# A change to a kernel

A Trainium2 kernel in raw Bass. Each change is traced through the code before it is run; then its result is given, and at the end why.

## The inputs

From the reference program:

~~~python
kernel_name = 'mk_prb_d2_jaxref_r8_84cf0d'
~~~

The reference program's inputs, by name, type and shape:

~~~text
L0_attn_x: float32 [8, 256, 128]
L0_attn_Wq: float32 [128, 128]
L0_attn_Wk: float32 [128, 128]
L0_attn_Wv: float32 [128, 128]
L0_attn_Wo: float32 [128, 128]
L0_attn_bo: float32 [128]
L0_attn_planes_T: float32 [8, 32]
L0_attn_protos_T: float32 [4, 16]
L0_attn_logit_temp: float32 []
L0_ffn_router_w: float32 [128, 8]
L0_ffn_router_b: float32 [8]
L0_ffn_w1: float32 [8, 128, 1024]
L0_ffn_b1: float32 [8, 1024]
L0_ffn_w2: float32 [8, 512, 128]
L0_ffn_b2: float32 [8, 128]
L1_attn_W_q: float32 [128, 128]
L1_attn_W_k: float32 [128, 128]
L1_attn_W_v: float32 [128, 128]
L1_attn_W_b: float32 [128, 4]
L1_attn_conv_w_q: float32 [128, 4]
L1_attn_conv_w_k: float32 [128, 4]
L1_attn_conv_w_v: float32 [128, 4]
L1_attn_fir_short_w: float32 [4, 32, 3]
L1_attn_fir_long_w: float32 [4, 32, 31]
L1_attn_W_fuse1: float32 [512, 256]
L1_attn_b_fuse1: float32 [256]
L1_attn_W_fuse2: float32 [256, 16]
L1_attn_b_fuse2: float32 [16]
L1_attn_others_log_tau: float32 [4]
L1_attn_norm_w: float32 [32]
L1_attn_W_o: float32 [128, 128]
L1_ffn_router_kernel_DE: float32 [128, 8]
L1_ffn_kernel_gating_EDF: float32 [8, 128, 256]
L1_ffn_kernel_up_EDF: float32 [8, 128, 256]
L1_ffn_kernel_down_EFD: float32 [8, 256, 128]
~~~

## The kernel

This version passes the check below. Parts that the changes do not touch are left out, as marked.

~~~python
import numpy as np
import concourse.bass as bass
from concourse import mybir
from contextlib import ExitStack
F32 = mybir.dt.float32
BF16 = mybir.dt.bfloat16
I32 = mybir.dt.int32
ALU = mybir.AluOpType
ACT = mybir.ActivationFunctionType
AX = mybir.AxisListType.X
NT = 16
NB = 8
T = 2048
EPS = 1e-5
NTL = (23, 39)
NWT = 4
ROW = 144
NXR = 10
GATES = ((0, 2), (2, 4), (4, 6), (6, 7), (7, 8))
NG = len(GATES)
ISQ8 = 1.0 / float(np.sqrt(np.float32(8.0)))
class Waits:
    def __init__(self, e):
        self.e = e
        self.past = {}
    def wait_ge(self, event, more=None):
        sem, value = event if more is None else (event, more)
        if value > self.past.get(id(sem), 0):
            self.past[id(sem)] = value
            self.e.wait_ge(sem, value)
    def wait_all(self, events):
        for event in events:
            self.wait_ge(event)
class Count:
    def __init__(self, sem):
        self.sem = sem
        self.n = 0
    def after(self, instruction):
        instruction.then_inc(self.sem, 1)
        self.n += 1
        return (self.sem, self.n)
    @property
    def last(self):
        return (self.sem, self.n)
class Fills:
    def __init__(self, filled, drained):
        self.filled, self.drained = filled, drained
        self.count = [0] * 8
        self.holder = [None] * 8
        self.of, self.before = {}, {}
    def plan(self, step, *banks):
        k = banks[0]
        self.count[k] += 1
        self.of[step] = (k, self.count[k])
        self.before[step] = {self.holder[b]: 0 for b in banks if self.holder[b] is not None}
        for b in banks:
            self.holder[b] = step
    def bank(self, step):
        return self.of[step][0]
    def free(self, step):
        return [self.empty(s) for s in self.before[step]]
    def full(self, step):
        k, n = self.of[step]
        return (self.filled[k], n)
    def empty(self, step):
        k, n = self.of[step]
        return (self.drained[k], n)
def weighted(steps, weight, others):
    total = sum(weight(s) for s in steps)
    res, seen, k = [], 0.0, 0
    for s in steps:
        res.append(s)
        seen += weight(s)
        while k < len(others) and (k + 1) * total <= seen * len(others) + 1e-9 * total:
            res.append(others[k])
            k += 1
    return res + others[k:]
def pipelined(steps, n):
    lags = [lag for _, lag in steps]
    return [(name, m - lag) for m in range(n + max(lags)) for name, lag in steps if 0 <= m - lag < n]
LATE = {'DVE1': {'bias': 1, 'av': 2},
 'ACT1': {'exp': 3, 'y0': 0}}
ROUND = [('lmm', 0, 0), ('bucket', 1), ('exp', 0, 0), ('sc', 1, 0), ('turn', 1), ('lmm', 0, 1), ('proj', -1), ('kv', 0), ('sc', 1, 1), ('exp', 0, 1),
        ('mt', 1), ('q', 0, 0), ('fin', 0, 0), ('pair', 1, 0), ('pair', 1, 1), ('fin', 0, 1), ('av', 1, 0), ('av', 1, 1), ('q', 0, 1), ('half', 1, 0),
        ('half', 1, 1), ('norm', 1)]
SHARE = {'lmm': 1, 'proj': 4, 'turn': 0.6, 'av': 0.3, 'kv': 4, 'fin': 0.6, 'exp': 4, 'sc': 2.5, 'q': 1, 'bucket': 0.3}
LAST = [('back0', 15), ('back0', 0), ('bucket',), ('wc',), ('sc', 0), ('back0', 8), ('back0', 7), ('back0', 2), ('sc', 1), ('turn',), ('back0', 3),
# ... lines 88 to 90 left out
TWO_PE = """
# ... lines 92 to 107 left out
TWO_DVE = """
# ... lines 109 to 118 left out
TWO_ACT = """
# ... lines 120 to 130 left out
TWO_POOL = """
# ... lines 132 to 137 left out
TWO_SP = """
# ... lines 139 to 142 left out
PLAN = {'lags0': (4, 3, 2),
 'ffn0': (('lmm', 1, 0), ('bucket', 7))}
def late(order, places):
    return [s for _, _, s in sorted((i + places.get(s[0], 0) + 0.5 * (s[0] in places), i, s) for i, s in enumerate(order))]
def order_one():
    attn = [("proj", 0)]
    for a in range(NB + 1):
        for name, back, *rest in ROUND:
            b = a - back
            if 0 <= b < NB and (name != "q" or b % 2 == 0):
                attn.append((name, b // 2 if name == "q" else b, *rest))
            if a == 0 and (name, *rest) == ("lmm", 0):
                attn += [("ds", 0)]
            elif a == 0 and name == "kv":
                attn += [("experts", 0)] + [("scatter", n) for n in range(12)]
            elif a == 0 and (name, *rest) == ("q", 1):
                attn += [("bias",)]
            elif a == 0 and (name, *rest) == ("fin", 0):
                attn += [("scatter", n) for n in range(12, NT)]
    ffn = pipelined(tuple(zip(("y0", "g0", "h0"), PLAN["lags0"])) + (("x0", 0),), NTL[0])
    lo, mid, hi = attn.index(PLAN["ffn0"][0]) + 1, attn.index(PLAN["ffn0"][1]), attn.index(("bucket", NB - 1))
    last = [(s[0], NB - 1) + s[1:] if s[0] in ("bucket", "turn", "sc", "mt", "pair", "av", "half", "norm") else s for s in LAST]
    return attn[:lo] + weighted(attn[lo:mid], lambda s: SHARE.get(s[0], 1), ffn) + [("diag",)] + attn[mid:hi] + last
class Pool:
    def __init__(self, units):
        self.units = {u: -1 for u in units}
    def take(self, at, until, n):
        order = sorted(self.units, key=lambda u: (max(self.units[u], -1), u))[:n]
        assert all(self.units[u] < at for u in order), (at, self.units)
        for u in order:
            self.units[u] = until
        return order
def steps(text):
    return [tuple(int(x) if x.isdigit() else x for x in word.split("@")[0].split(".")) for word in text.split()]
def banks_of(text):
    return [[int(x) for x in word.split("@")[1]] if "@" in word else [] for word in text.split()]
def plan_banks(psum, one, two):
    psum.plan(("wp",), 5)
# ... lines 181 to 185 left out
    def small(step, s):
        psum.plan(step, *single.take(at[s], at[s], 1)[0])
# ... lines 188 to 209 left out
    for s, banks in zip(steps(two), banks_of(two)):
# ... lines 211 to 213 left out
        elif s[0] == "ha":
            psum.plan(("hid",) + s[1:], *banks)
        elif s[0] == "fl" and s[2] == 0:
            psum.plan(s[:2], *banks)
        elif banks:
            psum.plan(s, *banks)
def build(nc, io, out):
    ctx = ExitStack()
    with ctx:
        def sem(name):
            return ctx.enter_context(nc.semaphore(name))
        def sb(name, shape, dt=F32):
            return ctx.enter_context(nc.sbuf_tensor(name, shape, dt))
        ONE = order_one()
        ps = ctx.enter_context(nc.psum_tensor("ps", [128, 4096], F32))
        psum = Fills([sem(f"filled{i}") for i in range(8)], [sem(f"drained{i}") for i in range(8)])
        plan_banks(psum, ONE, TWO_PE)
        def bank(step):
            return ps[:, 512 * psum.bank(step):512 * psum.bank(step) + 512]
        def unit(step):
            return ps[:, 512 * psum.bank(step):512 * psum.bank(step) + 1024]
        def first_done(J):
            return psum.full(("f0a", J) if J < NTL[0] else ("g1", J - NTL[0]))
        def s_full(step):
            return psum.filled[psum.bank(step)]
        def s_empty(step):
            return psum.drained[psum.bank(step)]
        X = sb("X", [128, NT, 128])
        XT = sb("XT", [128, NB, 259])
# ... lines 243 to 252 left out
        BIGN = 45526
        BIG = sb("BIG", [128, BIGN])
        cursor, scur = [0], [0]
        def take(n):
            a = cursor[0]
            cursor[0] += n
            assert cursor[0] <= BIGN, cursor
            return BIG[:, a:a + n]
        def tiny(n):
            a = scur[0]
            scur[0] += n
            assert scur[0] <= 1885
            return small[:, a:a + n]
# ... lines 266 to 277 left out
        SS = [take(512) for _ in range(2)]
        XS = [take(128) for _ in range(4)]
        XsT = [take(128) for _ in range(2)]
        YS = [take(128) for _ in range(3)]
        WTf = take(1024 * NWT)
        WT = [WTf[:, 1024 * k:1024 * k + 1024] for k in range(NWT)]
        YA = WTf.rearrange("p (k n d) -> p k n d", k=2, n=NT)
        ZR = take(512)
# ... lines 286 to 303 left out
        QT = take(2 * T).rearrange("p (u t) -> p u t", u=2)
        KV = take(NT * 256).rearrange("p (n c) -> p n c", n=NT)
        TH = take(1024).rearrange("p (g t) -> p g t", g=4)
        P = [take(2048) for _ in range(3)]
        YB = P[1].rearrange("p (n d) -> p n d", n=NT)
# ... lines 309 to 311 left out
        BV = [take(16 * 9 + 24) for _ in range(2)]
        bz = [take(512).rearrange("p (u q s) -> p u q s", u=2, q=2) for _ in range(2)]
        EX = take(4096)
        ET = [EX[:, 1024 * k:1024 * k + 1024] for k in range(4)]
        AT, ATT = b12w[:, 0:256], b12w[:, 256:512]
        Wproj = take(512)
        XN0 = EX[:, 2048:4096].rearrange("p (n d) -> p n d", n=NT)
        cursor[0] = shared
        take(4 * 512)
        VPf = take(8 * 287)
        VP = VPf.rearrange("p (b t) -> p b t", b=8)
        DC = VPf[:, 0:512].rearrange("p (k n) -> p k n", k=4)
        Vh = take(2048)
        WC = Vh[:, 0:512].rearrange("p (k n) -> p k n", k=4)
        XN1 = take(NT * ROW).rearrange("p (n d) -> p n d", n=NT)
        VBh = XN1.rearrange("p n d -> p (n d)")[:, 0:2048]
        KQT = take(4096)
        KNh = take(2048)
        LT = take(2048)
        TT = take(2048)
        early = cursor[0]
        STK = [take(4 * 574).rearrange("p (i x) -> p i x", i=4) for _ in range(2)]
        TMP = take(2048)
        FS, FL, DEL = take(2048), take(2048), take(2048)
        S2, U2 = (take(256).rearrange("p (b k) -> p b k", b=8) for _ in range(2))
        XR = [take(ROW) for _ in range(NXR)]
        LG = take(1024).rearrange("p (i g n) -> p i g n", i=4, g=8)
        SG = take(128).rearrange("p (i n) -> p i n", i=4)
        cursor[0] = early
        HID = take(4096).rearrange("p (m t) -> p m t", m=2)
# ... lines 342 to 346 left out
        Ykq = {1: kbT, 0: qnT}
        st6 = tiny(96).rearrange("p (n k) -> p n k", n=NT)
        mv = tiny(32).rearrange("p (n k) -> p n k", n=NT)
        rs, isc, mhalf = tiny(16), tiny(2), tiny(4)
        lg, oh, oh2, oh1 = (tiny(128).rearrange("p (n e) -> p n e", n=NT) for _ in range(4))
        l2 = oh
        mx8, m8b, m2 = tiny(16), tiny(16), tiny(16)
        pos, posi, exi, exf = tiny(32), tiny(32).bitcast(I32), tiny(40).bitcast(I32), tiny(40)
        MX = [tiny(64) for _ in range(2)]
        zzf, zo = tiny(256), tiny(32)
        zz, mixed = [zzf[:, 0:128], zzf[:, 128:256]], zzf[:, 0:144]
        ex8, gap = mixed[:, 0:128].rearrange("p (n e) -> p n e", n=NT), mixed[:, 128:144]
        own_rows, one_row = tiny(2), tiny(2)
        M16 = [tiny(16) for _ in range(2)]
# ... lines 361 to 364 left out
        ssq, rn, be, upd = tiny(64), tiny(64), tiny(64), tiny(64)
# ... lines 366 to 369 left out
        def v3(a):
            return a.rearrange("p (c k) -> p c k", k=32)
        def c4(a):
            return a.rearrange("p (b n k) -> p b n k", b=8, n=8)
        def fv(a):
            return a.rearrange("p (b t) -> p b t", b=8)
        def b4(a):
            return a.rearrange("p (b k) -> p b k", b=4)
        def bc_last(ap, n):
            return ap.rearrange("p (n o) -> p n o", o=1).to_broadcast([128, ap.shape[1], n])
        def bc_mid(ap, n):
            return ap.rearrange("p (o e) -> p o e", o=1).to_broadcast([128, n, ap.shape[1]])
        def last4(ap, n):
            return ap.rearrange("p b (n o) -> p b n o", o=1).to_broadcast([128, 8, ap.shape[2], n])
        def tokens(n):
            o = 3 + 128 * (n % 2)
            return XT[:, n // 2, o:o + 128]
        def part(a, m):
            lo, hi = GATES[m]
            return fv(a)[:, :, 32 * lo:32 * hi]
        def part4(a, m):
            lo, hi = GATES[m]
            return c4(a)[:, :, lo:hi, :]
        def wide(m):
            return 256 * (GATES[m][1] - GATES[m][0])
# ... lines 395 to 399 left out
        rows1 = nc.dram_tensor("rows1", (128 * NTL[1], ROW), F32, kind="Internal").ap()
        home1 = nc.dram_tensor("home1", (2 * T + 128 * NTL[1], 128), F32, kind="Internal").ap()
        XSd, YSd = [io["xs0"], rows1], [io["ys0"], home1]
        outf = out.rearrange("(n p) d -> p n d", p=128)
        def gate_views(m):
            lo, hi = GATES[m]
            lv = LGv[:, :, lo:hi, :]
            return lv, lv[:, :, :, 0:3], [lv[:, :, :, 8 + k] for k in range(4)]
        def blocks(i, w):
            v = DEL[:, 32 * i:32 * i + 1]
            return bass.AP(v.tensor, v.offset, [list(v.ap[0]), [528, 2], [1024, 2], [1, w]])
        d_x = [sem(f"d_x{c}") for c in range(4)]
        d_wp, d_c, d_wa, d_w0, d_w1, d_w3 = (sem("d_" + n) for n in ("wp", "c", "wa", "w0", "w1", "w3"))
        WP_ALL, C_ALL, WA_ALL, W0_ALL, W1_ALL, W3_ALL = 48, 16, 48, 64, 16 * 8, 16 * 18
        d_zero = [sem(f"d_zero{i}") for i in range(2)]
        ZERO_ALL = [16 * 6, 16 * NTL[1]]
        d_scat = [sem(f"d_scatter{i}") for i in range(2)]
        SCAT_ALL = [16 * 16, 16 * 16]
        d_first = [sem(f"d_first{i}") for i in range(2)]
        d_xs = [sem(f"d_xs{k}") for k in range(4)]
        d_xr = [sem(f"d_xr{k}") for k in range(NXR)]
        d_wt = [sem(f"d_wt{k}") for k in range(NWT)]
        wt_count, wt_here = [0] * NWT, {}
        for J in range(sum(NTL)):
            wt_count[J % NWT] += 16 if J < NTL[0] else 32
            wt_here[J] = (d_wt[J % NWT], wt_count[J % NWT])
        d_w2 = [sem(f"d_w2{k}") for k in range(4)]
        d_ys = [sem(f"d_ys{k}") for k in range(3)]
        d_ya = [[[sem(f"d_ya{u}{c}{k}") for k in range(2)] for c in range(2)] for u in range(2)]
        d_back = [sem(f"d_back{b}") for b in range(NB)]
        d_out = sem("d_out")
        d_stack = [sem(f"d_stack{k}") for k in range(2)]
        d_home = [sem(f"d_home{k}") for k in range(3)]
        def row_stored(J):
            k, j = J % 3, J - NTL[0]
            return (d_ys[k], 16 * (J // 3 + 1)) if j < 0 else (d_home[k], 16 * (j // 3 + 1))
        def ys_stored(L):
            return [row_stored(NTL[0] + NTL[1] * L - 1 - k) for k in range(3)]
# ... lines 438 to 463 left out
        def _(e):
# ... lines 465 to 468 left out
            def clear():
                rows = XSd[0].rearrange("(n p) d -> p n d", p=128)
                w.wait_ge(pool_made, ZERO)
                for n in range(0, NTL[0], 4):
                    k = min(4, NTL[0] - n)
                    e.dma_start(rows[:, n:n + k, :], ZR[:, 0:128 * k].rearrange("p (n d) -> p n d", n=k)).then_inc(d_zero[0], 16)
            def prepare(lo, hi):
                w.wait_ge(blank_ready, 3)
                for n in range(lo, hi):
                    e.dma_start(XSd[1][128 * n:128 * n + 128, :], blank[:, n, :]).then_inc(d_zero[1], 16)
# ... lines 479 to 509 left out
            def weights(L, j):
                J = j + NTL[0] * L
                w.wait_ge(ex_ready, L + 1)
                if J >= NWT:
                    w.wait_ge(first_done(J - NWT))
                x = expert[J] = e.value_load(exi[0:1, j:j + 1], min_val=0, max_val=7)
                for o, n, name in ((0, 1024, "w1"),) if L == 0 else ((0, 256, "wg"), (256, 256, "wu")):
                    e.dma_start(WT[J % NWT][:, o:o + n], io[name][bass.ds(x, 1), :, :].rearrange("e p n -> p (e n)")).then_inc(d_wt[J % NWT], 16)
            def second(L, j):
                J = j + NTL[0] * L
                if J >= 4:
                    w.wait_ge(psum.full(("y0", J - 4) if J - 4 < NTL[0] else ("y1", J - 4 - NTL[0])))
                n = 2 if L else 4
                e.dma_start(W2T[J % 4][:, 0:128 * n].rearrange("p (j n) -> p j n", j=n),
                            io["wd" if L else "w2"][bass.ds(expert[J], 1), :, :].rearrange("e (j p) n -> p (e j) n", p=128)).then_inc(d_w2[J % 4], 16)
            def fetch(L, j):
                weights(L, j)
                J = j + NTL[0] * L
                if L == 0:
                    w.wait_ge(d_scat[0], SCAT_ALL[0])
                    if J >= 4:
                        w.wait_ge(psum.full(("h0", J - 4)))
                    e.dma_start(XS[J % 4], XSd[0][128 * j:128 * j + 128, :]).then_inc(d_xs[J % 4], 16)
                if j > L:
                    second(L, j - L - 1)
                if j == NTL[L] - 1:
                    for i in range(j - L, j + 1):
                        second(L, i)
            def store(j):
                w.wait_ge(psum.empty(("y0", j)))
                e.dma_start(YSd[0][128 * j:128 * j + 128, :], YS[j % 3]).then_inc(d_ys[j % 3], 16)
            for s in ONE:
                if s[0] == "x0":
                    fetch(0, s[1])
                    prepare(min(2 * s[1], NTL[1]), min(2 * s[1] + 2, NTL[1]))
# ... lines 545 to 571 left out
        def _(e):
            w = Waits(e)
            def layernorm(name, c, base):
                step = (name, c)
                for j in range(4):
                    w.wait_ge(xn_ready, base + 4 * c + j + 1)
                    if j == 0:
                        w.wait_all(psum.free(step))
                    src = (XN1 if base else XN0)[:, 4 * c + j, 0:128]
                    t = e.transpose(bank(step)[:, 128 * j:128 * j + 128], src, ident[:, :])
                t.then_inc(s_full(step), 1)
            def router(L, weights, name, chunks):
                step = ("rt", L)
                if L == 0:
                    w.wait_ge(d_wa, WA_ALL)
                for c in chunks:
                    if c == 0:
                        w.wait_all(psum.free(step))
                    w.wait_ge(psum.empty((name, c)))
                    for i in range(4 * c, 4 * c + 4):
                        t = e.matmul(bank(step)[:, 8 * i:8 * i + 8], tokens(i), weights, start=True, stop=True)
                if c == 3:
                    t.then_inc(s_full(step), 1)
            def dispatch(L):
                step = ("ds", L)
                w.wait_ge(pool_made, UT)
                w.wait_all(psum.free(step))
                w.wait_ge(oh_ready, L + 1)
                e.matmul(bank(step)[:, 0:128], UTb[:, :], OHb[:, :], start=True, stop=True)
                e.matmul(bank(step)[:, 128:256], onesb[:, :], OHb[:, :], start=True, stop=True).then_inc(s_full(step), 1)
# ... lines 602 to 606 left out
            def project(s):
                b = s[1]
                w.wait_ge(psum.empty(("wp",)))
                w.wait_ge(psum.empty(("ln0", b // 2)))
                for gg in range(2):
                    step = s + (gg,)
                    w.wait_all(psum.free(step))
                    for h in range(2):
                        g = 2 * gg + h
                        t = e.matmul(bank(step)[:, 256 * h:256 * h + 256], Wproj[:, 128 * g:128 * g + 128],
                                     XT[:, b, 3:259], start=True, stop=True)
                    t.then_inc(s_full(step), 1)
# ... lines 619 to 624 left out
            for s in ONE[1:]:
# ... lines 626 to 640 left out
                elif k == "lmm":
# ... lines 642 to 645 left out
                    for g in range(4):
                        w.wait_ge(psum.empty(("proj", b, g // 2)))
                        for q in range(4):
                            r, step = slice(32 * q, 32 * q + 32), s + (q // 2,)
                            o = 512 * (q % 2) + 128 * g
                            t = e.matmul(unit(step)[:, o:o + 128], TH[r, g, 128 * i:128 * i + 128], PBd[r, :], start=True, stop=True)
                            if g == 3 and q % 2:
                                t.then_inc(s_full(step), 1)
                elif k == "bucket":
# ... lines 655 to 671 left out
                elif k == "sc":
# ... lines 673 to 676 left out
                    for u in range(2):
                        w.wait_ge(psum.empty(("q", b // 2, u)))
                        for j in range(4):
                            r, step = slice(32 * j, 32 * j + 32), s + (j // 2,)
                            o = 512 * (j % 2) + 256 * u
                            t = e.matmul(unit(step)[:, o:o + 256], QT[r, u, 256 * b + 128 * i:256 * b + 128 * i + 128],
                                         bz[b % 2][r, u, :, :], start=True, stop=True)
                            if u and j % 2:
                                t.then_inc(s_full(step), 1)
                elif k == "mt":
# ... lines 687 to 694 left out
                elif k == "pair":
# ... lines 696 to 699 left out
                    for p in range(2):
                        for j in range(4):
                            r, step = slice(32 * j, 32 * j + 32), s + (j // 2,)
                            o = 512 * (j % 2) + 256 * p
                            t = e.matmul(unit(step)[:, o:o + 256], bz[b % 2][r, u, p, :], QT[r, u, 256 * b:256 * b + 256], start=True, stop=True)
                            if p and j % 2:
                                t.then_inc(s_full(step), 1)
                elif k == "av":
# ... lines 708 to 779 left out
            def hidden(m, j):
                for c in range(4):
                    w.wait_ge(psum.empty(("fl", c)))
                    w.wait_ge(psum.empty(("fs", c)))
                step = ("hid", m, j)
                w.wait_all(psum.free(step))
                lo, hi = GATES[m]
                for r, src in enumerate((XT[:, :, 3 + 32 * lo:3 + 32 * hi], part(FS, m), part(FL, m))):
                    e.matmul(bank(step)[:, 0:wide(m)], wf1[:, r, 128 * j:128 * j + 128], src, start=(r == 0), stop=False)
            def products(step, u, parts, n):
                for b in range(4):
                    for h in range(4):
                        r = slice(32 * h, 32 * h + 32)
                        for k, (lhs, rhs) in enumerate(parts):
                            t = e.matmul(bank(step)[r, 32 * b:32 * b + 32], c4(lhs)[r, 4 * u + b, n, :], rhs[r, 4 * u + b, :],
                                         start=(k == 0), stop=(k == len(parts) - 1))
                t.then_inc(s_full(step), 1)
            for s in steps(TWO_PE):
# ... lines 798 to 800 left out
                elif k == "pj":
                    _, v, c = s
                    w.wait_all(psum.free(s))
                    if v == 2:
                        w.wait_ge(psum.empty(("wc",)))
                        for j in range(4):
                            t = e.matmul(bank(s)[:, :], WC[:, j, :], XT[:, 2 * c:2 * c + 2, j:j + 256], start=(j == 0), stop=(j == 3))
                    else:
                        t = e.matmul(bank(s)[:, :], wqkv1[:, v, :], XT[:, 2 * c:2 * c + 2, 3:259], start=True, stop=True)
                    t.then_inc(s_full(s), 1)
# ... lines 811 to 871 left out
                elif k == "r1":
                    _, n, u = s
                    if n:
                        w.wait_ge(psum.empty(("r0", n, u)))
                    else:
                        w.wait_ge(vb_ready, 1)
                        for g in range(4 * u, 4 * u + 4):
                            w.wait_ge(psum.empty(("bo", g)))
                    w.wait_all(psum.free(s))
                    products(s, u, [(TT, Rr if n else c4(VBh)[:, :, 0, :])], n)
                elif k == "rs":
                    _, n, u = s
# ... lines 884 to 886 left out
                elif k == "ro":
# ... lines 888 to 891 left out
                    w.wait_all(psum.free(s))
                    products(s, u, ([(qnT, St[n % 2])] if n else []) + [(LT, Ut[n % 2])], n)
                elif k == "ha":
                    hidden(s[1], s[2])
# ... lines 896 to 906 left out
                elif k == "fin":
                    _, u, c = s
                    w.wait_ge(ot_ready, NG if u else 2)
                    w.wait_ge(scaled_ready, 1)
                    w.wait_all(psum.free(s))
# ... lines 912 to 930 left out
                elif k == "y1":
                    j = s[1]
                    J = NTL[0] + j
# ... lines 934 to 940 left out
        def _(e):
# ... lines 942 to 944 left out
            def settle():
                w.wait_ge(own.last)
            def to_heads(dst, src):
                return e.transpose(dst, src)
            def moments(c):
                for i in range(4 * c, 4 * c + 4):
                    st = own.after(e.bn_stats(st6[:, i, :], X[:, i, :]))
                w.wait_ge(st)
                for i in range(4 * c, 4 * c + 4):
                    own.after(e.bn_aggr(mv[:, i, :], st6[:, i, :]))
                settle()
                e.tensor_scalar(rs[:, 4 * c:4 * c + 4], mv[:, 4 * c:4 * c + 4, 1], EPS, None, ALU.add).then_inc(moments_ready, 1)
            def normalise(XN, c):
                for i in range(4 * c, 4 * c + 4):
                    e.tensor_scalar(XN[:, i, 0:128], X[:, i, :], mv[:, i, 0:1], rs[:, i:i + 1], ALU.subtract, ALU.mult).then_inc(xn_ready, 1)
            def first_max(src, m, dst):
                own.after(e.tensor_reduce(m, src, AX, ALU.max))
                settle()
                own.after(e.tensor_tensor(dst, src, bc_last(m, 8), ALU.is_equal))
                settle()
                own.after(e.tensor_tensor(dst, dst, bc_mid(wdesc, NT), ALU.mult))
                settle()
                own.after(e.tensor_reduce(m8b, dst, AX, ALU.max))
                settle()
                own.after(e.tensor_tensor(dst, dst, bc_last(m8b, 8), ALU.is_equal))
                settle()
            def count(L, masks):
                OHe = KV1[:, 0:128]
                if L == 0:
                    own.after(e.tensor_copy(en(OHe), masks[0]))
                else:
                    own.after(e.tensor_tensor(en(OHe), masks[0], masks[1], ALU.add))
                settle()
                e.tensor_copy(OHb[:, :], OHe).then_inc(oh_ready, 1)
            def dispatch(L, masks):
# ... lines 980 to 1000 left out
                for k, m in enumerate(masks):
# ... lines 1002 to 1004 left out
                    settle()
                e.tensor_copy(posi[:, 0:16 * len(masks)], pos[:, 0:16 * len(masks)]).then_inc(pos_ready, 1)
            def experts(L):
                ntl = NTL[L]
                CM, end = KV1[:, 384:768], exf[:, 8:16]
                v = CM[:, 0:8 * ntl].rearrange("p (j e) -> p j e", e=8)
                own.after(e.tensor_tensor(v, bc_mid(end, ntl), bc_last(jio[:, 0:ntl], 8), ALU.is_le))
                settle()
                own.after(e.tensor_reduce(exf[:, 0:ntl], v, AX, ALU.add))
                settle()
                own.after(e.tensor_scalar(exf[:, 0:ntl], exf[:, 0:ntl], 7.0, None, ALU.min))
                settle()
                e.tensor_copy(exi[:, 0:ntl], exf[:, 0:ntl])
                e.tensor_scalar(ohT[:, 0:ntl], exf[:, 0:ntl], cst[:, 256:257], None, ALU.is_equal).then_inc(ex_ready, 1)
# ... lines 1019 to 1045 left out
            w.wait_ge(psum.full(step))
            e.tensor_tensor(lg, bank(step)[:, 0:128].rearrange("p (n e) -> p n e", n=NT), bc_mid(rb_b, NT), ALU.add).then_inc(s_empty(step), 1)
            w.wait_ge(d_c, C_ALL)
            w.wait_ge(psum.empty(step))
            first_max(lg, mx8, oh)
            count(0, [oh])
            for s in late(ONE, LATE["DVE1"]):
# ... lines 1053 to 1074 left out
                elif k == "fin":
# ... lines 1076 to 1082 left out
                    if b:
                        inverse.then_inc(rz_ready, 1)
                    else:
                        own.after(inverse)
                        settle()
# ... lines 1088 to 1160 left out
                elif k == "mom":
                    c = s[1]
                    for b in (2 * c, 2 * c + 1):
                        w.wait_ge(d_back[b], 32)
                        w.wait_ge(psum.empty(("wo", b)))
                    x = X[:, 4 * c:4 * c + 4, :]
# ... lines 1167 to 1169 left out
                elif k == "ln1":
                    c = s[1]
                    w.wait_ge(rstd_ready, 4 + c + 1)
                    normalise(XN1, c)
            w.wait_ge(itau_exp, 1)
            own.after(e.reciprocal(itau, itau))
# ... lines 1176 to 1178 left out
            w.wait_ge(psum.full(step))
            e.tensor_copy(lg, bank(step)[:, 0:128].rearrange("p (n e) -> p n e", n=NT)).then_inc(s_empty(step), 1)
            w.wait_ge(psum.empty(step))
            first_max(lg, mx8, oh1)
# ... lines 1183 to 1206 left out
            for s in steps(TWO_DVE):
# ... lines 1208 to 1211 left out
                elif k == "cv":
# ... lines 1213 to 1217 left out
                    for back in (1, 2, 3):
                        tap = y[:, :, back:256]
                        t = e.scalar_tensor_tensor(tap, x[:, :, 0:256 - back], cw[:, v, 3 - back:4 - back], tap, ALU.mult, ALU.add)
                        if back < 3:
                            own.after(t)
                            settle()
                        else:
                            t.then_inc(s_empty(step), 1)
                elif k == "lh":
# ... lines 1227 to 1263 left out
                elif k == "kt":
# ... lines 1265 to 1267 left out
                    settle()
                    to_heads(*((kbT[:, h], KBh[:, h]) if s[1] else (knT[:, h], KNh[:, h]))).then_inc(kq_ready[u], 1)
                elif k == "qq":
                    w.wait_ge(q_square, 2)
# ... lines 1272 to 1330 left out
                elif k == "rs":
# ... lines 1332 to 1334 left out
                    if n:
                        w.wait_ge(psum.full(("ro", n - 1, u)))
                        w.wait_ge(psum.empty(("rs", n - 1, u)))
                        e.tensor_tensor(new, old, b4(bank(s)[:, 0:128]), ALU.add).then_inc(s_empty(s), 1)
                    else:
                        e.tensor_copy(new, b4(bank(s)[:, 0:128])).then_inc(s_empty(s), 1)
                elif k == "ro":
# ... lines 1342 to 1431 left out
                elif k == "nt":
# ... lines 1433 to 1435 left out
                    if m < 3:
                        w.wait_ge(rms_ready, m + 1)
                    else:
                        w.wait_ge(root_ready, m - 2)
                        own.after(e.reciprocal(q1, q1))
# ... lines 1441 to 1456 left out
                elif k == "g1":
                    j = s[1]
                    J = NTL[0] + j
# ... lines 1460 to 1471 left out
        def _(e):
# ... lines 1473 to 1480 left out
            def transposed(step, c):
                w.wait_ge(psum.full(step))
                e.activation(XT[:, 2 * c:2 * c + 2, 3:259], bank(step).rearrange("p (b t) -> p b t", b=2), ACT.Copy).then_inc(s_empty(step), 1)
            def sorted_in(s, J):
                w.wait_ge(psum.full(s))
                if J >= 2:
                    j = J - 2
                    w.wait_ge(first_done(j))
                e.activation(XsT[J % 2], bank(s)[:, 0:128], ACT.Copy).then_inc(s_empty(s), 1)
            def tanh(s):
                b = s[1]
                for gg in range(2):
                    step = s + (gg,)
                    w.wait_ge(psum.full(step))
                    if b:
                        w.wait_ge(psum.full(("lmm", b - 1, 1, 1)))
                    e.activation(TH[:, 2 * gg:2 * gg + 2, :], bank(step)[:, :].rearrange("p (g t) -> p g t", g=2), ACT.Tanh).then_inc(s_empty(step), 1)
# ... lines 1498 to 1506 left out
            for s in late(ONE[1:], LATE["ACT1"]):
# ... lines 1508 to 1525 left out
                    x = bank(s).rearrange("p (u q s) -> p u q s", u=2, q=2)
                    for q in range(2):
                        t = e.activation(bz[b % 2][:, :, q, :], x[:, :, q, :], ACT.Identity, scale=own_rows[:, q:q + 1], bias=one_row[:, q:q + 1])
                    t.then_inc(bz_ready, 1)
                    if b:
                        w.wait_ge(psum.full(("turn", b - 1)))
                    e.activation(EVb, bank(s), ACT.Copy).then_inc(s_empty(s), 1)
                elif k == "pair":
                    _, b, u = s
                    for v in range(2):
                        step = s + (v,)
                        w.wait_ge(psum.full(step))
                        if b:
                            w.wait_ge(psum.full(("av", b - 1, u)))
                        elif u:
                            w.wait_ge(d_scat[0], SCAT_ALL[0])
                            w.wait_ge(psum.full(("ln0", 3)))
                        e.activation(ET[2 * u + v], unit(step), ACT.Exp, scale=ISQ8).then_inc(s_empty(step), 1)
                elif k == "av":
                    _, b, u = s
                    w.wait_ge(psum.full(s))
                    if b:
                        w.wait_ge(psum.full(("half", b - 1, u)))
                    e.activation(EVa[u], bank(s), ACT.Copy).then_inc(s_empty(s), 1)
                elif k == "norm":
                    w.wait_ge(psum.full(s))
                    if s[1]:
                        w.wait_ge(psum.full(("wo", s[1] - 1)))
                    e.activation(ATT, bank(s)[:, 0:256], ACT.Copy).then_inc(s_empty(s), 1)
                elif k == "h0":
                    sorted_in(s, s[1])
# ... lines 1557 to 1577 left out
            for s in steps(TWO_ACT):
                k = s[0]
                if k == "pj":
# ... lines 1581 to 1583 left out
                    if v == 2:
                        e.activation(VP[:, 2 * c:2 * c + 2, 31:287], x, ACT.Silu).then_inc(s_empty(s), 1)
                    else:
                        e.activation(fv(Ykq[v])[:, 2 * c:2 * c + 2, :], x, ACT.Copy, scale=cw[:, v, 3:4]).then_inc(newest[v], 1)
                elif k == "sl":
# ... lines 1589 to 1606 left out
                elif k in ("fl", "fs"):
                    c = s[1]
                    w.wait_ge(psum.full(s))
                    w.wait_ge(q_norm, 1)
                    e.activation((FS if k == "fs" else FL)[:, 512 * c:512 * c + 512], bank(s), ACT.Copy).then_inc(s_empty(s), 1)
                elif k == "beta":
                    w.wait_ge(psum.empty(("beta", 3)))
# ... lines 1614 to 1626 left out
                elif k == "px":
                    e.activation(zzf[:, 200 + s[1]:201 + s[1]], one_col, ACT.Sqrt if s[1] else ACT.Exp)
                elif k == "pr":
                    m = s[1]
                    lv, p3, q = gate_views(m)
                    w.wait_ge(gate_v, 2 * m + 1)
                    e.activation(q[0], lv[:, :, :, 3], ACT.Tanh, scale=0.5).then_inc(gate_tanh, 1)
                    w.wait_ge(gate_v, 2 * m + 2)
                    e.activation(p3, p3, ACT.Exp).then_inc(gate_exp, 1)
                elif k == "nm":
                    m = s[1]
                    w.wait_ge(sum_ready, m + 1)
                    e.activation(part4(FLh, m), part4(DEL, m), ACT.Square).then_inc(square_ready, 1)
                elif k == "nr":
                    m = s[1]
                    q1 = gate_views(m)[2][0]
                    w.wait_ge(var_ready, m + 1)
                    e.activation(q1, q1, ACT.Sqrt).then_inc(root_ready, 1)
                elif k == "x1":
                    j = s[1]
                    J = NTL[0] + j
                    w.wait_ge(d_scat[1], SCAT_ALL[1])
                    if j >= NXR:
                        w.wait_ge(psum.full(("h1", j - NXR)))
                        w.wait_ge(row_stored(J - NXR))
                    e.dma_start(XR[j % NXR], XSd[1][128 * j:128 * j + 128, :]).then_inc(d_xr[j % NXR], 16)
                elif k == "h1":
                    sorted_in(s, NTL[0] + s[1])
                elif k == "g1":
                    j = s[1]
                    J = NTL[0] + j
                    w.wait_ge(psum.full(s))
                    if j >= 2:
                        w.wait_ge(psum.empty(("g1", j - 2)))
                    e.activation(TH2[J % 2][:, 0:256], bank(s)[:, 0:256], ACT.Silu).then_inc(gate1_ready, 1)
                elif k == "y1":
                    j = s[1]
                    J = NTL[0] + j
# ... lines 1665 to 1672 left out
        def _(e):
# ... lines 1674 to 1679 left out
            def rstd(c, n):
                sl = slice(4 * c, 4 * c + 4)
                w.wait_ge(pool_made, 2)
                w.wait_ge(moments_ready, n)
                e.tensor_tensor(rs[:, sl], rs[:, sl], mhalf, ALU.pow).then_inc(rstd_ready, 1)
# ... lines 1685 to 1714 left out
                part.after(e.tensor_copy(bpart, x))
                w.wait_ge(part.last)
                part.after(e.tensor_tensor(rest, bpart, thirds[0:96, j:j + 1].to_broadcast([96, 384]), ALU.mult))
                w.wait_ge(part.last)
                part.after(e.tensor_tensor(x, x, rest, ALU.subtract))
                w.wait_ge(part.last)
            w.wait_ge(pool_made, B120)
            e.tensor_copy(b12[0:96, :], x).then_inc(bias_ready, 1)
            def scatter(L, k, n, xn, done):
                e.indirect_dma_start(XSd[L], bass.IndirectOffsetOnAxis(ap=posi[:, 16 * k + n:16 * k + n + 1], axis=0),
                                     xn[:, n, :], None).then_inc(done, 16)
            def name_rows(k, lo, hi):
                e.tensor_copy(XN1[:, lo:hi, 128:129].bitcast(I32),
                              ids[:, 16 * k + lo:16 * k + hi].rearrange("p (n o) -> p n o", o=1)).then_inc(ids_ready, 1)
                e.tensor_copy(XN1[:, lo:hi, 129:130], share[k][:, lo:hi].rearrange("p (n o) -> p n o", o=1)).then_inc(ids_ready, 1)
            for s in ONE:
                k = s[0]
                if k == "fin":
                    _, b, i = s
                    n = 2 * b + i
                    if b:
                        v = P[n % 3].rearrange("p (l r) -> p l r", r=16)
                        w.wait_ge(rz_ready, n - 1)
                        e.tensor_tensor(v, v, bc_last(zz[i], 16), ALU.mult).then_inc(p_ready, 1)
                elif k == "scatter":
                    w.wait_ge(pos_ready, 1)
                    w.wait_ge(xn_ready, 16)
                    w.wait_ge(d_zero[0], ZERO_ALL[0])
                    scatter(0, 0, s[1], XN0, d_scat[0])
                elif k == "mom":
                    rstd(s[1], 4 + s[1] + 1)
                elif k == "back0":
                    n = s[1]
                    w.wait_all(ys_stored(0))
                    w.wait_ge(psum.full(("bucket", NB - 2)))
                    e.indirect_dma_start(YB[:, n, :], None, YSd[0], bass.IndirectOffsetOnAxis(ap=posi[:, n:n + 1], axis=0)).then_inc(d_back[n // 2], 16)
            w.wait_ge(psum.empty(("ln1", 3)))
            w.wait_ge(psum.full(("wc",)))
            e.memset(VP[:, :, 0:31], 0.0).then_inc(pad_ready, 1)
            e.memset(XN1[:, :, 128:ROW], 0.0).then_inc(ids_ready, 1)
            w.wait_ge(ids_ready, 1)
            w.wait_ge(share_ready, 1)
            name_rows(0, 0, NT)
            for s in steps(TWO_POOL):
                k = s[0]
                if k == "scatter1":
                    kk, n = s[1] // NT, s[1] % NT
                    w.wait_ge(pos_ready, 2)
                    w.wait_ge(d_zero[1], ZERO_ALL[1])
                    if kk and n % 8 == 0:
                        w.wait_ge(d_first[n // 8], 16 * 8)
                        name_rows(1, n, n + 8)
                    w.wait_ge(ids_ready, 3 + 2 * kk * (n // 8 + 1))
                    scatter(1, kk, n, XN1, d_scat[1] if kk else d_first[n // 8])
                elif k == "qq":
                    w.wait_ge(q_norm, 1)
                    e.tensor_tensor(qrn, qss, mhalf[:, 0:1].to_broadcast([128, 64]), ALU.pow).then_inc(q_norm, 1)
                elif k == "vh":
                    w.wait_ge(beta_ready, 1)
                    w.wait_ge(vh_ready, 1)
                    w.wait_ge(d_scat[1], SCAT_ALL[1])
                    e.tensor_tensor(v3(VBh), v3(Vh), bc_last(be, 32), ALU.mult).then_inc(vb_ready, 1)
                elif k == "clear":
                    w.wait_ge(ssq_ready, 2)
                    e.memset(TMP, 0.0).then_inc(m_zero, 1)
                elif k == "cb":
                    m = s[1]
                    w.wait_ge(gate_ready, m + 1)
                    w.wait_ge(filters_turned, 2 * m + 2)
                    fl = part4(FLh, m)
                    e.tensor_tensor(fl, fl, last4(gate_views(m)[0][:, :, :, 1], 32), ALU.mult).then_inc(long_done, 1)
                    w.wait_ge(vb_ready, 1)
                    vh = part4(Vh, m)
                    e.tensor_tensor(vh, vh, last4(gate_views(m)[2][3], 32), ALU.mult).then_inc(skip_done, 1)
                elif k == "nm":
                    m = s[1]
# ... lines 1791 to 1794 left out
                elif k == "y1":
                    j = s[1]
                    J = NTL[0] + j
# ... lines 1798 to 1800 left out
def kernel(**inputs):
# ... lines 1802 to 1829 left out
    a["b12"] = _np.tile(_np.concatenate([g["L0_ffn_b1"], g["L0_ffn_b2"]], axis=1), (3, 1))
# ... lines 1831 to 1837 left out
    a["nw"] = _np.tile(g["L1_attn_norm_w"], 4).reshape(128, 1)
# ... lines 1839 to 1867 left out
    for name, v in a.items():
        v = _np.ascontiguousarray(v)
        arrays[f"in_{name}"] = v
        io[name] = nc.dram_tensor(f"in_{name}", v.shape, _mybir.dt.from_np(v.dtype), kind="ExternalInput").ap()
    for name, n in (("xs0", 23), ("ys0", 23), ("xs1", 39), ("ys1", 39)):
        io[name] = nc.dram_tensor(name, (128 * n, 128), _mybir.dt.float32, kind="Internal").ap()
    out = nc.dram_tensor("out_0", (2048, 128), _mybir.dt.float32, kind="ExternalOutput").ap()
# ... lines 1875 to 1878 left out
~~~

## The check

Each version is built for the chip and then run in the instruction-level simulator with its race detector on. The run must end, and the outputs must be finite and agree with the reference within bounds. A version can fail by a data race, a semaphore race, a deadlock, NaN or inf, wrong values, a read of memory that it has not written, or a refusal by the build. The simulator fills memory that was never written with NaN and refuses most reads of bytes that still belong to an earlier tile.

## Change 1, to the kernel above

~~~diff
--- before.py
+++ after.py
@@ -1727,6 +1727,7 @@
                 e.tensor_copy(XN1[:, lo:hi, 128:129].bitcast(I32),
                               ids[:, 16 * k + lo:16 * k + hi].rearrange("p (n o) -> p n o", o=1)).then_inc(ids_ready, 1)
                 e.tensor_copy(XN1[:, lo:hi, 129:130], share[k][:, lo:hi].rearrange("p (n o) -> p n o", o=1)).then_inc(ids_ready, 1)
+            begun = []
             for s in ONE:
                 k = s[0]
                 if k == "fin":
@@ -1747,6 +1748,10 @@
                     n = s[1]
                     w.wait_all(ys_stored(0))
                     w.wait_ge(psum.full(("bucket", NB - 2)))
+                    if len(begun) >= 3:
+                        m = begun[-3]
+                        w.wait_ge(d_back[m // 2], 16 * sum(x // 2 == m // 2 for x in begun[:-2]))
+                    begun.append(n)
                     e.indirect_dma_start(YB[:, n, :], None, YSd[0], bass.IndirectOffsetOnAxis(ap=posi[:, n:n + 1], axis=0)).then_inc(d_back[n // 2], 16)
             w.wait_ge(psum.empty(("ln1", 3)))
             w.wait_ge(psum.full(("wc",)))
@@ -1765,6 +1770,9 @@
                         w.wait_ge(d_first[n // 8], 16 * 8)
                         name_rows(1, n, n + 8)
                     w.wait_ge(ids_ready, 3 + 2 * kk * (n // 8 + 1))
+                    if s[1] >= 3:
+                        m = s[1] - 3
+                        w.wait_ge(*((d_scat[1], 16 * (m - 15)) if m >= NT else (d_first[m // 8], 16 * (m % 8 + 1))))
                     scatter(1, kk, n, XN1, d_scat[1] if kk else d_first[n // 8])
                 elif k == "qq":
                     w.wait_ge(q_norm, 1)
~~~

### Trace

1. Diff by hunk.
 - Hunk 1: adds the Python list `begun` before Pool's `for s in ONE` loop. No instruction.
 - Hunk 2: in `back0`, from the fourth gather on, adds a Pool wait on `d_back[m // 2]`, where m is the third-last gather begun. It touches the `d_back` semaphores. The gather into `YB[:, n, :]` is unchanged.
 - Hunk 3: in `scatter1`, from index 3 on, adds a Pool wait on `d_first[m // 8]` or `d_scat[1]` with m = `s[1] - 3`. The scatter into `XSd[1]` is unchanged.

2. Build and names. `begun` is defined in the same function before its use. `w.wait_ge(event, more)` accepts `(sem, value)`, and `*(...)` unpacks one such pair. `Waits.past` drops a wait for a value above 0 only where an equal or larger value was already waited for. No tile, operand or space changes, so nothing here is for the build to refuse.

3. Can hunk 2 hang? m was appended by an earlier trip, and the requested count covers only members of `begun[:-2]`, all issued earlier on this queue. Their increments come from DMA completion and need no later Pool instruction. The value is 16 or 32, and two gathers feed each `d_back[b]`. The consumer's `w.wait_ge(d_back[b], 32)` agrees with that. No hang.

4. Hunk 2 by hand, with the printed order 15, 0, 8, 7, 2, 3.
 - n=7: `begun` = [15, 0, 8], m=15, wait `d_back[7]` >= 16. Gather 14 is not issued, so only gather 15 can fill it.
 - n=2: `begun` = [15, 0, 8, 7], m=0, wait `d_back[0]` >= 16. Gather 1 is not issued. Clean.
 - n=3: m=8, wait `d_back[4]` >= 16. Gather 9 is not issued. Clean.
 - The next gather, call it x (its place is in the left-out tail of `LAST`): `begun` = [15, 0, 8, 7, 2, 3], m=7, wait on `d_back[3]`.
 - The one after x: `begun` = [15, 0, 8, 7, 2, 3, x], m=2, `begun[:-2]` = [15, 0, 8, 7, 2]. The count for pair 1 is 1, so the wait is `d_back[1]` >= 16.

5. Which increments can meet that last wait? Gather 2 and gather 3 both carry `.then_inc(d_back[n // 2], 16)` on `d_back[1]`. Gather 3 was issued after waiting only for gather 8's semaphore, and nothing waited for gather 2 before it. Both may be in flight. The Trainium skill's DMA page states that SWDGE posts a +1 from each of 16 engines, that two in-flight DMAs sharing one semaphore can mix their counts, and that two DMAs on the same queue are not ordered in completion. So 16 can be reached by gather 3 alone or by a mixture. The original used only the total, 32, on this semaphore, which is unambiguous. The suspicion stands: different increments can meet the new wait.

6. Hunk 3 by hand, taking `scatter1` indices in ascending order (the text of `TWO_POOL` is left out).
 - s[1]=3: m=0, wait `d_first[0]` >= 16. Scatters 0, 1 and 2 all increment `d_first[0]`, and none has been waited for. Three producers can meet 16.
 - s[1]=10: m=7, wait `d_first[0]` >= 128. This is the full total and is clean.
 - s[1]=11: m=8, wait `d_first[1]` >= 16 with 8, 9 and 10 outstanding. Same ambiguity.
 - s[1]=19: m=16, wait `d_scat[1]` >= 16 with 16, 17 and 18 outstanding.
 - s[1]=31: m=28, wait `d_scat[1]` >= 208 while 29 and 30 may be outstanding.
 The original waits use complete totals: `16 * 8` for each `d_first` and `SCAT_ALL[1]` = 256.

7. Do data depend on the early passage? The added waits only throttle. Readers of `YB` still need 32, `name_rows(1, ...)` still needs 128, and `x1` still needs 256. The memory ordering of the passing code is not weakened, so neither a data race nor wrong values follows. Later increments still add up to the same totals.

8. Weighing. The build and the termination look sound, and the values would be right. The new waits ask for a partial count of semaphores that several unordered gathers or scatters raise at once. The first such wait is `d_back[1]` >= 16 with gathers 2 and 3 outstanding; the scatter waits repeat the fault. A detector that checks which increments can satisfy a wait should report this on any schedule. The forecast is a semaphore race.

Verdict before the run: it fails with a semaphore race (chance of passing: 10 in 100).

### Result

The version failed with a semaphore race.

~~~text
SemaphoreRace: Pool (I-9078) waits for semaphore $166 d_back1 >= 16, which can be met by Pool (I-9067) (incremented it to 16) and also by Pool (I-9071) (incremented it to 32): on hardware the wait may pass after either.
~~~

## Trying a fix

Steps 4 and 5 found it: I-9078 is the `d_back[1]` >= 16 wait; I-9067 and I-9071 are gathers 2 and 3, raising $166 to 16 and 32. Step 6's scatter waits repeat the slip. Each throttle wait must count every increment already issued on its semaphore.

~~~diff
--- before.py
+++ after.py
@@ -1751,5 +1751,5 @@
                     if len(begun) >= 3:
                         m = begun[-3]
-                        w.wait_ge(d_back[m // 2], 16 * sum(x // 2 == m // 2 for x in begun[:-2]))
+                        w.wait_ge(d_back[m // 2], 16 * sum(x // 2 == m // 2 for x in begun))
                     begun.append(n)
                     e.indirect_dma_start(YB[:, n, :], None, YSd[0], bass.IndirectOffsetOnAxis(ap=posi[:, n:n + 1], axis=0)).then_inc(d_back[n // 2], 16)
@@ -1761,4 +1761,5 @@
             w.wait_ge(share_ready, 1)
             name_rows(0, 0, NT)
+            scattered = []
             for s in steps(TWO_POOL):
                 k = s[0]
@@ -1771,7 +1772,9 @@
                         name_rows(1, n, n + 8)
                     w.wait_ge(ids_ready, 3 + 2 * kk * (n // 8 + 1))
-                    if s[1] >= 3:
-                        m = s[1] - 3
-                        w.wait_ge(*((d_scat[1], 16 * (m - 15)) if m >= NT else (d_first[m // 8], 16 * (m % 8 + 1))))
+                    if scattered and len(scattered) % 3 == 0:
+                        for m in scattered[-3:]:
+                            lane = min(m // 8, 2)
+                            w.wait_ge((d_first + d_scat[1:])[lane], 16 * sum(min(x // 8, 2) == lane for x in scattered))
+                    scattered.append(s[1])
                     scatter(1, kk, n, XN1, d_scat[1] if kk else d_first[n // 8])
                 elif k == "qq":
~~~

Every added wait now asks for all increments issued so far on its semaphore, so no subset meets it, and later increments are issued behind the wait. Gathers stay at most three in flight; scatters go in groups of three. All awaited DMAs are already issued, so no deadlock should follow. Totals 32, 128 and 256 stay. The left-out orders are counted from lists; a hidden use of these semaphores is the remaining risk. Chance of passing: 90 in 100.

The patched version passed the check.

The run confirms the cure on `d_back` in the simulator; the patched version was not run on a chip. No run tested the scatter hunk alone. The "must" in the try is stricter than the rule: a wait may leave out an issued increment that is ordered after the ones it counts. The patch orders more than a limit of three needs: when the third-last gather's partner is one of the two gathers issued after it, Pool waits for both, and the scatters drain completely after every three, so a scatter no longer starts as soon as the third-last one lands.

## Why change 1 failed

An increment that a wait does not count is harmless if ordered after the wait or after the increments counted. The message reports an increment ordered in neither way; the Trainium skill's DMA page gives the hardware reason. Before the change, every printed wait on these semaphores asked for a full total.

In the failing version a chip would lose only some throttling (not run): printed consumers still wait for `d_back[b], 32`, `16 * 8` and `SCAT_ALL[1]`.

The trace in hindsight. The forecast was right, by the true cause; step 5 decided it.

Step 5 has one false "only": "Gather 3 was issued after waiting only for gather 8's semaphore". Pool had by then also waited for gather 15 (before 7) and gather 0 (before 2). The finding stands, since none of these covers gather 2.

Step 6 took the scatter order as ascending because `TWO_POOL` is left out. Its values 16, 128, 16, 16 and 208 recount correctly under that order. The first run's message says nothing about those waits; the patched version replaces them with counts kept in a list, which need no assumed order. Step 4's unseen gather x does not affect the count.

To carry over. When a wait asks for part of a semaphore's total, list every increment of that semaphore, from any queue, that is not ordered after the wait. Where these are DMA increments of 16 whose landing the waiting engine does not yet know, as here, each must be counted by the wait or be ordered after the increments that it counts; any other makes the wait a race.
